# A change to a kernel

A Trainium2 kernel in raw Bass. Each change is traced through the code before it is run; then its result is given, and at the end why.

## The inputs

From the reference program:

~~~python
kernel_name = 'mk_gnn_ffn_d2_gnn_r32_d45c2d'
~~~

The reference program's inputs, by name, type and shape:

~~~text
x: float32 [256, 512]
src: int32 [4352]
dst: int32 [4352]
edge_type_32: int32 [4352]
edge_weight1: float32 [4352, 1]
L0_gnn_weight: float32 [512, 512]
L0_gnn_bias: float32 [512]
L0_ffn_gate_w: float32 [64, 512]
L0_ffn_gate_b: float32 [64]
L0_ffn_w1: float32 [64, 512, 256]
L0_ffn_w3: float32 [64, 512, 256]
L0_ffn_w2: float32 [64, 256, 512]
L1_gnn_bases: float32 [8, 512, 512]
L1_gnn_w_comp: float32 [32, 8]
L1_gnn_h_bias: float32 [512]
L1_ffn_W: float32 [8, 512, 512]
~~~

## The kernel

This version passes the check below. Parts that the changes do not touch are left out, as marked.

~~~python
import concourse.bass as bass
from concourse import mybir
from contextlib import ExitStack
def build(nc, x, src, dst, etype, ew, w0, bias0, gate_w, gate_b, w1, w3, w2, bases, w_comp, bias1, wf, out):
    fp32, bf16, i32, u32 = mybir.dt.float32, mybir.dt.bfloat16, mybir.dt.int32, mybir.dt.uint32
    f32r = mybir.dt.float32r
    ALU = mybir.AluOpType
    ACT = mybir.ActivationFunctionType
    AX = mybir.AxisListType.X
    P = 128
    N, D = x.shape
    T = N // P
    K = D // P
    EDGES = src.shape[0]
    EC = EDGES // P
    E, _, M = w1.shape
    MC = M // P
    R, B = w_comp.shape
    NBIN = wf.shape[0]
# ... lines 20 to 24 left out
    NRING = 4
    PR = 4
    ROUNDS = E // 2 // PR
    EDGE_ROUND = 1
    U = K * D
    NP = E // 2
    NOVMAX = 32
    NEG, TAKEN = -1.0e30, -3.0e30
    CELLS = N * N
    ROWS = CELLS + P
    table = nc.dram_tensor("cell_table", [ROWS, B], fp32, kind="Internal").ap()
    ctx = ExitStack()
    with ctx:
        def sb(name, shape, dt=fp32):
            return ctx.enter_context(nc.sbuf_tensor(name, shape, dt))
        def sem(name):
            return ctx.enter_context(nc.semaphore(name))
        raw = sb("raw", [P, NRING, U])
        raw2 = sb("raw2", [P, NRING, M * D // P])
        whi = sb("whi", [P, 2, U + M * D // P], f32r)
        wlo = sb("wlo", [P, 2, U + M * D // P], f32r)
        fr = sb("split_arena", [P, 6144], f32r)
        extra = sb("extra", [P, EDGES])
        areg = sb("areg", [P, EDGES])
# ... lines 49 to 52 left out
        ident = sb("ident", [P, P])
        before = sb("before", [P, P])
        onesb = sb("onesb", [P, 1], bf16)
        ones = sb("ones", [P, P])
        iota_n = sb("iota_n", [P, N], bf16)
        iota_w = sb("iota_w", [P, W])
        identb = sb("identb", [P, P], bf16)
# ... lines 60 to 81 left out
        csum_now = sb("csum_now", [P, B])
# ... lines 83 to 105 left out
        oincl = sb("oincl", [P, E])
        ov_e = sb("ov_e", [P, 1])
        ov_m = sb("ov_m", [P, 1])
        ov_k = sb("ov_k", [P, NOVMAX])
# ... lines 110 to 116 stand in the diff
        D1 = oneh[:, NH * N:2 * NH * N].rearrange("p (c n) -> p c n", n=N)
        eqb = extra[:, EDGES // 2:EDGES].bitcast(bf16).rearrange("p (c q) -> p c q", q=P)
        rel_v = raw[:, 1:4, :].rearrange("p a b -> p (a b)")[0:R, 0:EDGES]
        rel_i = rel_v.bitcast(i32)
        relh = rel_v.bitcast(bf16)[:, 0:EDGES]
        relh_c = relh.rearrange("r (p c) -> r c p", c=EC)
        keyrow = areg[:, :].rearrange("p (c q) -> p c q", q=P)
        eq = extra[:, 0:EDGES // 2].bitcast(bf16).rearrange("p (c q) -> p c q", q=P)
        atab = areg[:, 0:T * N * B].rearrange("p (t d b) -> p t d b", t=T, b=B)
        zero = pa[:, 0:ROWS * B // P // 8]
# ... lines 127 to 140 left out
        coef3 = pa[:, 1280:1280 + 3 * EC * B // 2].bitcast(bf16).rearrange("p (c i b) -> p c i b", c=EC, i=3)
# ... lines 142 to 147 left out
        yw = pa[:, 2560:3072]
        xg = fr[:, 0:2048].rearrange("p (u k q s) -> p u k q s", u=2, k=K, q=4)
        hiT = fr[:, 3072:3840].rearrange("p (h m s) -> p h m s", h=2, m=MC)
        PT = fr[:, 3840:4352].rearrange("p (u t s) -> p u t s", u=2, t=T)
# ... lines 152 to 157 stand in the diff
        ps = ctx.enter_context(nc.psum_tensor("ps", [P, 8, 512], fp32))
        s_x, s_w0, s_edges, s_ew, s_wc, s_rel = (sem(n) for n in (
            "x_loaded", "w0_loaded", "edges_loaded", "ew_loaded", "wcomp_loaded", "relations_loaded"))
        s_gate, s_gateb, s_b0, s_b1 = (sem(n) for n in ("gate_loaded", "gateb_loaded", "bias0_loaded", "bias1_loaded"))
        s_unit = [sem(f"unit{i}_loaded") for i in range(NRING)]
        s_two = [sem(f"w2_{i}_loaded") for i in range(NRING)]
        s_zeroset, s_zeroed, s_cellsum, s_scat, s_atab = (sem(n) for n in (
            "zero_set", "table_zeroed", "cell_sums_made", "scattered", "table_loaded"))
        s_const, s_dve, s_pool = sem("constants_made"), sem("dve_chain"), sem("pool_chain")
        s_key, s_onehot, s_keyrow, s_keyrow_sb, s_eq, s_relh = (sem(n) for n in (
            "key_made", "onehots_made", "keyrow_done", "keyrow_copied", "equalities_made", "relation_onehot_made"))
        s_coefps, s_coef, s_csps = sem("coef_product"), sem("coef_made"), sem("cellsum_product")
        s_adj, s_T0, s_T0sb, s_o0, s_h1, s_hT, s_hTsb = (sem(n) for n in (
            "adj_made", "adj_h_product", "adj_h_copied", "gcn_product", "h1_made", "hT_done", "hT_copied"))
        s_gT, s_gTsb, s_logit, s_score, s_sel, s_rank, s_route, s_ovtab = (sem(n) for n in (
            "gateT_done", "gateT_copied", "logits_done", "scores_made", "selected", "ranks_done", "routed", "overflow_listed"))
        s_P, s_xgp, s_xgh, s_xgl, s_PTp, s_PT = (sem(n) for n in (
            "onehot_made", "gather_done", "gathered_hi", "gathered_lo", "PT_product", "PT_copied"))
        s_uhi, s_ulo, s_uused, s_2hi, s_2lo, s_used = (sem(n) for n in (
            "unit_hi", "unit_lo", "units_used", "w2_hi", "w2_lo", "experts_used"))
        s_sg, s_hid, s_T, s_Th, s_Tl, s_gsp, s_gs = (sem(n) for n in (
            "silu_made", "hidden_made", "hidden_transposed", "hiddenT_hi", "hiddenT_lo", "slot_weight_product", "slot_weight"))
        s_yh, s_yl, s_comb, s_padded, s_h1st, s_rest, s_hb, s_ovd = (sem(n) for n in (
            "y_hi", "y_lo", "combined", "padding_zeroed", "thirds_act", "rests_pool", "h_thirds_made", "overflow_diag"))
# ... lines 182 to 187 stand in the diff
        o_w, o_P, o_xgp, o_xg, o_gs, o_PT, o_up, o_silu, o_hh, o_T, o_Tc, o_down, o_y, o_done = (
            sem("over_" + n) for n in ("loaded", "onehot", "gather", "xg_copied", "slot_weight", "PT_copied", "up",
                                       "silu", "hidden", "transposed", "hiddenT_copied", "down", "y_copied", "done"))
        s_h2, s_zp, s_zhi, s_zlo, s_h3, s_h3T, s_h3Tsb = (sem(n) for n in (
            "h2_made", "ah_product", "ah_hi", "ah_lo", "h3_made",
            "h3T_done", "h3T_copied"))
        s_mb, s_hm, s_mrow, s_fin, s_out = (sem(n) for n in (
# ... lines 195 to 197 left out
        def _(sp):
            sp.dma_start(xcur[:, :, :], x.rearrange("(t p) d -> p t d", p=P)).then_inc(s_x, 16)
            sp.dma_start(w0_sb, w0.rearrange("(p k) o -> p k o", k=K)).then_inc(s_w0, 16)
            def load_unit(slot, e):
                one = bass.ds(e, 1)
                sp.dma_start(raw[:, slot, 0:U // 2], w1[one].rearrange("a (p k) m -> p (a k m)", k=K)).then_inc(s_unit[slot], 16)
                sp.dma_start(raw[:, slot, U // 2:U], w3[one].rearrange("a (p k) m -> p (a k m)", k=K)).then_inc(s_unit[slot], 16)
            def load_two(slot, e):
                sp.dma_start(raw2[:, slot, :], w2[bass.ds(e, 1)].rearrange("a (p k) m -> p (a k m)", k=MC)).then_inc(s_two[slot], 16)
            def load_units(q, slot, free=None):
                for i in range(2):
                    if free is not None:
                        sp.wait_ge(s_ulo, 2 * free + 2 * i + 2)
                    load_unit(slot + i, 2 * q + i)
            def load_twos(q, slot, free=None):
                for i in range(2):
                    if free is not None:
                        sp.wait_ge(s_2lo, free + i + 1)
                    load_two(slot + i, 2 * q + i)
# ... lines 217 to 240 left out
            for b in range(B + NBIN):
                e = E + b
                of = bases[b] if b < B else wf[b - B]
                sp.wait_ge(s_ulo, 2 * (e - NRING) + 2)
                for half in range(2):
                    cols = slice(half * U // 2, (half + 1) * U // 2)
                    sp.dma_start(raw[:, e % NRING, cols],
                                 of.rearrange("(p k) o -> p (k o)", k=K)[:, cols]).then_inc(s_unit[e % NRING], 16)
# ... lines 249 to 253 left out
        def _(pool):
            gp = nc.gpsimd
            chain = [0]
            def link(ins):
                chain[0] += 1
                ins.then_inc(s_pool, 1)
                pool.wait_ge(s_pool, chain[0])
# ... lines 261 to 274 left out
            gp.tensor_copy(identb[:, :], ident[:, :]).then_inc(s_const, 1)
            gp.memset(zero, 0.0).then_inc(s_zeroset, 1)
            gp.memset(fr[:, 0:3840].bitcast(fp32), 0.0).then_inc(s_padded, 1)
# ... lines 278 to 283 left out
            gp.tensor_tensor(h_r, h[:, :, :], hb[:, 0], ALU.subtract).then_inc(s_rest, 1)
            pool.wait_ge(s_h1st, 2)
            gp.tensor_tensor(h_r, h_r, hb[:, 1], ALU.subtract).then_inc(s_rest, 1)
# ... lines 287 to 292 left out
            gp.tensor_tensor(eqb, eq, before[:, :].unsqueeze(1).to_broadcast([P, EC, P]),
                             ALU.mult).then_inc(s_eq, 1)
            def two_lo(e, b, slot):
                pool.wait_ge(s_2hi, e + 1)
                gp.tensor_tensor(wlo[:, b, U:], raw2[:, slot, :], whi[:, b, U:].bitcast(fp32), ALU.subtract).then_inc(s_2lo, 1)
            for e in range(4, 8):
                two_lo(e, e % 2, e % NRING)
# ... lines 300 to 302 left out
            link(gp.tensor_scalar(idxf[:, :], key[:, :], spare[:, 0:1], None, ALU.subtract))
            link(gp.tensor_tensor(idxf[:, :], idxf[:, :], isdup[:, :], ALU.mult))
            link(gp.tensor_tensor(idxf[:, :], key[:, :], idxf[:, :], ALU.subtract))
            link(gp.tensor_copy(idx[:, :], idxf[:, :]))
            def scatter(c, one):
                if not (isinstance(c, int) and c == 0):
                    pool.wait_ge(s_scat, 16 * c)
                gp.tensor_copy(idx_now[:, :], idx[:, one])
                gp.tensor_copy(csum_now[:, :], csum[:, one, :].rearrange("p c b -> p (c b)")).then_inc(s_now, 1)
                pool.wait_ge(s_now, c + 1)
# ... lines 313 to 339 stand in the diff
                if b >= 2:
                    pool.wait_ge(s_uused, E + B + b - 1)
                gp.tensor_tensor(zz[:, b % 2, 1], hT3[:, 1].bitcast(fp32),
                                 mrow[:, b, :].unsqueeze(1).to_broadcast([P, K, N]), ALU.mult).then_inc(s_hml, 1)
        @block.scalar
        def _(act):
            sc = nc.scalar
# ... lines 347 to 357 left out
            sc.activation(den[:, 0:1], ones[:, 0:1], ACT.Sigmoid)
            act.wait_ge(s_T0, 1)
            sc.copy(hT[:, :, :], ps[:, 6:8, :].rearrange("p a (k n) -> p (a k) n", k=2)).then_inc(s_T0sb, 1)
            act.wait_ge(s_gT, 1)
            sc.copy(gT[:, :, :], ps[:, 4, 0:K * E].rearrange("p (k e) -> p k e", k=K)).then_inc(s_gTsb, 1)
            for t in range(T):
                act.wait_ge(s_y0, t + 1)
                sc.copy(y0[:, t, :], ps[:, t, :]).then_inc(s_y0sb, 1)
            act.wait_ge(s_zeroset, 1)
            tz = table.rearrange("(p r) b -> p (r b)", p=P)
            q = ROWS * B // P // 8
            for i in range(8):
                act.dma_start(tz[:, i * q:(i + 1) * q], zero).then_inc(s_zeroed, 16)
            for e in range(2):
                act.wait_ge(s_unit[e], 32)
                for half in range(2):
                    c = slice(half * U // 2, (half + 1) * U // 2)
                    sc.copy(whi[:, e, c], raw[:, e, c]).then_inc(s_uhi, 1)
            for g in range((EC + 3) // 4):
                n = min(4, EC - 4 * g)
                act.wait_ge(s_keyrow, g + 1)
                sc.copy(areg[:, g * 512:g * 512 + n * P], ps[:, g % 2, 0:n * P]).then_inc(s_keyrow_sb, 1)
            act.wait_ge(s_h1, 1)
            sc.copy(hb[:, 0], h[:, :, :]).then_inc(s_h1st, 1)
            act.wait_ge(s_hT, 1)
            sc.copy(hT[:, 0:2, :], ps[:, 2, :].rearrange("p (k n) -> p k n", k=2)).then_inc(s_hTsb, 1)
# ... lines 384 to 387 left out
            sc.copy(hb[:, 1], h_r).then_inc(s_h1st, 1)
            act.wait_ge(s_rest, 2)
            sc.copy(hb[:, 2], h_r).then_inc(s_hb, 1)
            def early(p, n):
                return isinstance(p, int) and p < n
            def times(e, slot):
                return e // NRING + 1 if isinstance(e, int) else (e - slot) // NRING + 1
            def unit_hi(e, b, slot, fill, half):
                if half == 0:
                    act.wait_ge(s_unit[slot], 32 * (fill + 1))
                    if not early(e, 2):
                        act.wait_ge(s_uused, e - 1)
                c = slice(half * U // 2, (half + 1) * U // 2)
                sc.copy(whi[:, b, c], raw[:, slot, c]).then_inc(s_uhi, 1)
            def two_hi(e, b, slot, fill):
                act.wait_ge(s_two[slot], 16 * (fill + 1))
                if not early(e, 2):
                    act.wait_ge(s_used, e - 1)
                sc.copy(whi[:, b, U:], raw2[:, slot, :]).then_inc(s_2hi, 1)
            def gathered_hi(p, u):
                act.wait_ge(s_xgp, p + 1)
                sc.copy(xg[:, u, :, 0::3, :], ps[:, 0, :].rearrange("p (k i s) -> p k i s", k=K, i=2)).then_inc(s_xgh, 1)
            def y_hi(p):
                act.wait_ge(s_used, 2 * p + 2)
                sc.copy(yy[:, 0, :], ps[:, 4, :]).then_inc(s_yh, 1)
            def pair(p, j, r, last=False):
                u = j % 2
                at, nxt = 2 * u, 2 * (1 - u)
                fill = r * (PR // 2) + j // 2
                nfill = fill + u
                def cross(i):
# ... lines 419 to 433 stand in the diff
                act.wait_ge(s_T, p + 1)
                sc.copy(own_slots(hiT[:, 0]), ps[:, 1, 0:MC * P].rearrange("p (m i s) -> p m i s", m=MC, i=2)).then_inc(s_Th, 1)
                act.wait_ge(s_PTp, p + 1)
                sc.copy(PT[:, u], ps[:, 5, 0:T * P].rearrange("p (t s) -> p t s", t=T)).then_inc(s_PT, 1)
                two_hi(2 * p + 1, 1, at + 1, fill)
# ... lines 439 to 451 stand in the diff
            with act.If(nov > 0):
                with act.Fori(0, nov) as v:
                    act.wait_ge(o_xgp, v + 1)
                    sc.copy(xw, ps[:, 0, 0:K * W].rearrange("p (k s) -> p k s", k=K)).then_inc(o_xg, 1)
                    sc.copy(PTw[0:W, :], ps[0:W, 5, 0:T * P]).then_inc(o_PT, 1)
                    act.wait_ge(o_up, v + 1)
                    sc.activation(sg[0:W, :], ps[0:W, 2, 0:M], ACT.Silu).then_inc(o_silu, 1)
# ... lines 459 to 468 stand in the diff
                    act.wait_ge(s_uused, E + b - 1)
                sc.copy(zz[:, b % 2, 0], ps[:, 2 * (b % 2):2 * (b % 2) + 2, :].rearrange("p a (k n) -> p (a k) n", k=2)).then_inc(s_zhi, 1)
            links_hi(0)
# ... lines 472 to 477 stand in the diff
            for g in range(NBIN // 2):
                act.wait_ge(s_mrow, 2 * g + 2)
                sc.copy(mrow[:, 2 * g:2 * g + 2, :], ps[:, g, :].rearrange("p (b n) -> p b n", b=2)).then_inc(s_mrow_sb, 1)
            for b in range(B, B + NBIN):
                split_next(b)
        @block.vector
        def _(dve):
            v_ = nc.vector
            chain = [0]
            def link(ins):
                chain[0] += 1
                ins.then_inc(s_dve, 1)
                dve.wait_ge(s_dve, chain[0])
            def unit_lo(e, b, slot, half):
                c = slice(half * U // 2, (half + 1) * U // 2)
                dve.wait_ge(s_uhi, 2 * e + half + 1)
                v_.tensor_tensor(wlo[:, b, c], raw[:, slot, c], whi[:, b, c].bitcast(fp32), ALU.subtract).then_inc(s_ulo, 1)
            def rsqrt(out_, in_, add):
                link(v_.tensor_scalar(nw_v[:, :], in_, add, None, ALU.add))
                link(v_.tensor_scalar(nw_i[:, :], nw_v[:, :].bitcast(i32), 1, None, ALU.logical_shift_right))
                link(v_.tensor_scalar(out_.bitcast(i32), nw_i[:, :], -1.0, float(0x5F3759DF), ALU.mult, ALU.add))
                for _ in range(3):
                    link(v_.scalar_tensor_tensor(out=nw_t[:, :], in0=out_, scalar=-0.5, in1=nw_v[:, :],
                                                 op0=ALU.mult, op1=ALU.mult))
                    link(v_.tensor_tensor(nw_t[:, :], nw_t[:, :], out_, ALU.mult))
                    link(v_.scalar_tensor_tensor(out=out_, in0=nw_t[:, :], scalar=1.5, in1=out_,
                                                 op0=ALU.add, op1=ALU.mult))
# ... lines 505 to 519 left out
            v_.scalar_tensor_tensor(out=key[:, :], in0=srcf[:, :], scalar=float(N), in1=dstf[:, :],
                                    op0=ALU.mult, op1=ALU.add).then_inc(s_key, 1)
# ... lines 522 to 541 left out
            v_.tensor_copy(links[:, :, :], ps[:, 2:4, 0:N]).then_inc(s_lk, 1)
# ... lines 543 to 554 left out
            for t in range(T):
                v_.tensor_scalar(y0[:, t, :], y0[:, t, :], dinv[:, t:t + 1], None, ALU.mult).then_inc(s_y0d, 1)
# ... lines 557 to 572 left out
            v_.tensor_tensor(coef[:, :, :], ps[:, 5, 0:EC * B].rearrange("p (c b) -> p c b", b=B),
                             ew_sb[:, :].unsqueeze(2).to_broadcast([P, EC, B]), ALU.mult).then_inc(s_coef, 1)
# ... lines 575 to 603 left out
            link(v_.tensor_tensor(gw[:, :, :], scores[:, :, :], sel[:, :, :], ALU.mult))
            link(v_.tensor_reduce(den[:, :], gw[:, :, :], AX, ALU.add))
            link(v_.reciprocal(den[:, :], den[:, :]))
            for t in range(T):
                link(v_.tensor_scalar(gw[:, t, :], gw[:, t, :], den[:, t:t + 1], SCALE, ALU.mult, ALU.mult))
            dve.wait_ge(s_rank, 1)
            link(v_.scalar_tensor_tensor(out=rankm[:, :, :], in0=ps[:, 5, 0:T * E].rearrange("p (t e) -> p t e", t=T),
                                         scalar=1.0, in1=sel[:, :, :], op0=ALU.add, op1=ALU.mult))
            link(v_.tensor_scalar(rankm[:, :, :], rankm[:, :, :], -1.0, None, ALU.add))
            def early(p, n):
                return isinstance(p, int) and p < n
            iota_b = iota_w[:, :].unsqueeze(1).to_broadcast([P, 2, W])
            def make_onehots(p, u):
                if not early(p, 2):
                    dve.wait_ge(s_PTp, p - 1)
                for t in range(T):
                    ranks = rankm[:, t, bass.ds(2 * p, 2)].unsqueeze(2).to_broadcast([P, 2, W])
# ... lines 621 to 625 left out
            unit_lo(1, 1, 1, 1)
            link(v_.tensor_copy(gwb[:, :, :, 0], gw[:, :, :]))
            link(v_.tensor_tensor(gw_r[:, :, :], gw[:, :, :], gwb[:, :, :, 0], ALU.subtract))
            link(v_.tensor_copy(gwb[:, :, :, 1], gw_r[:, :, :]))
            link(v_.tensor_tensor(gw_r[:, :, :], gw_r[:, :, :], gwb[:, :, :, 1], ALU.subtract))
            v_.tensor_copy(gwb[:, :, :, 2], gw_r[:, :, :]).then_inc(s_route, 1)
            v_.tensor_copy(cnt[:, :], ps[:, 5, T * E:T * E + E]).then_inc(s_sel, 1)
            def two_lo(e, b, slot):
                dve.wait_ge(s_2hi, e + 1)
                v_.tensor_tensor(wlo[:, b, U:], raw2[:, slot, :], whi[:, b, U:].bitcast(fp32), ALU.subtract).then_inc(s_2lo, 1)
            def gathered_lo(p, u):
                dve.wait_ge(s_xgh, p + 1)
                v_.tensor_tensor(xg[:, u, :, 1:3, :], ps[:, 0, :].rearrange("p (k i s) -> p k i s", k=K, i=2),
                                 xg[:, u, :, 0::3, :].bitcast(fp32), ALU.subtract).then_inc(s_xgl, 1)
            def slot_weights(p):
                dve.wait_ge(s_gsp, p + 1)
                for i in range(2):
# ... lines 643 to 645 left out
            def y_lo(p):
                dve.wait_ge(s_yh, p + 1)
                v_.tensor_tensor(yy[:, 1, :], ps[:, 4, :], yy[:, 0, :].bitcast(fp32), ALU.subtract).then_inc(s_yl, 1)
            def pair(p, j, last=False, twos=False):
                u = j % 2
                at, nxt = 2 * u, 2 * (1 - u)
                def add_parts(i):
                    dve.wait_ge(s_cross, 2 * p + i + 1)
# ... lines 654 to 661 stand in the diff
                v_.scalar_tensor_tensor(out=hid, in0=act13[:, M:2 * M], scalar=gs[:, 0:1], in1=sg,
# ... lines 663 to 669 stand in the diff
                    y_lo(p - 1)
# ... lines 671 to 685 stand in the diff
                        make_onehots(p + 2, j % 2)
            def list_windows():
                dve.wait_ge(s_sel, 2)
                link(v_.tensor_scalar(ovc[:, :], cnt[:, :], float(W), None, ALU.is_gt))
                for q in range(2, N // W):
                    link(v_.scalar_tensor_tensor(out=ovc[:, :], in0=cnt[:, :], scalar=float(W * q), in1=ovc[:, :],
                                                 op0=ALU.is_gt, op1=ALU.add))
                link(v_.tensor_tensor_scan(out=oincl[:, :], data0=ones[:, 0:E], data1=ovc[:, :], initial=0.0,
                                           op0=ALU.mult, op1=ALU.add))
                link(v_.tensor_scalar(osel[:, :], oincl[:, :], pidx[:, 0:1], None, ALU.is_le))
                link(v_.tensor_reduce(ov_e[:, :], osel[:, :], AX, ALU.add))
                link(v_.tensor_tensor(osel[:, :], osel[:, :], ovc[:, :], ALU.mult))
                link(v_.tensor_reduce(ov_m[:, :], osel[:, :], AX, ALU.add))
                link(v_.tensor_tensor(ov_m[:, :], pidx[:, :], ov_m[:, :], ALU.subtract))
                link(v_.tensor_scalar(ov_m[:, :], ov_m[:, :], 1.0, float(W), ALU.add, ALU.mult))
                v_.tensor_scalar(ov_d[:, 0:NOVMAX], ident[:, 0:NOVMAX], ov_e[:, 0:1], None, ALU.mult)
                v_.tensor_scalar(ov_d[:, NOVMAX:], ident[:, 0:NOVMAX], ov_m[:, 0:1], None, ALU.mult).then_inc(s_ovd, 1)
                dve.wait_ge(s_coef, 1)
                link(v_.tensor_copy(coef3[:, :, 0, :], coef[:, :, :]))
                link(v_.tensor_tensor(coef[:, :, :], coef[:, :, :], coef3[:, :, 0, :], ALU.subtract))
                link(v_.tensor_copy(coef3[:, :, 1, :], coef[:, :, :]))
                link(v_.tensor_tensor(coef[:, :, :], coef[:, :, :], coef3[:, :, 1, :], ALU.subtract))
# ... lines 708 to 712 left out
            v_.tensor_copy(dup[:, :], ps[:, 5, EC * B:EC * (B + 1)])
            v_.tensor_copy(csum[:, :, :], ps[:, 5, 0:EC * B].rearrange("p (c b) -> p c b", b=B)).then_inc(s_cellsum, 1)
            o = EC * (B + 1)
            v_.tensor_copy(ov_i[:, 0:NOVMAX], ps[:, 5, o:o + NOVMAX])
            v_.tensor_copy(ov_k[:, :], ps[:, 5, o + NOVMAX:o + 2 * NOVMAX]).then_inc(o_done, 1)
            v_.tensor_copy(ov_i[:, NOVMAX:NOVMAX + 1], oincl[:, E - 1:E]).then_inc(s_ovtab, 1)
# ... lines 719 to 725 stand in the diff
            with dve.If(nov > 0):
                with dve.Fori(0, nov) as v:
                    e = dve.value_load(ov_i[0:1, bass.ds(v, 1)], min_val=0, max_val=E - 1)
                    for t in range(T):
                        last = v_.scalar_tensor_tensor(
                            out=Pb[:, 0, t, 0:W], in0=rankm[:, t, bass.ds(e, 1)].to_broadcast([P, W]),
                            scalar=ov_k[:, bass.ds(v, 1)], in1=iota_w[:, :], op0=ALU.subtract, op1=ALU.is_equal)
# ... lines 733 to 737 left out
                    v_.scalar_tensor_tensor(out=hid[0:W, :], in0=ps[0:W, 2, M:2 * M], scalar=gs[0:W, 0:1], in1=sg[0:W, :],
                                            op0=ALU.mult, op1=ALU.mult).then_inc(o_hh, 1)
# ... lines 740 to 742 left out
            dve.wait_ge(s_comb, NP)
            for t in range(T):
                link(v_.tensor_tensor(xcur[:, t, :], xcur[:, t, :], ps[:, 6 + t, :], ALU.add))
            norm_stats()
            for t in range(T):
# ... lines 748 to 760 stand in the diff
                                 zz[:, b % 2, 0].bitcast(fp32), ALU.subtract).then_inc(s_zlo, 1)
            links_lo(0)
# ... lines 763 to 771 stand in the diff
                last = v_.tensor_scalar(h[:, t, :], xcur[:, t, :], mv[:, t, 0:1], rstd[:, t:t + 1],
                                        ALU.subtract, ALU.mult)
            last.then_inc(s_h3, 1)
            dve.wait_ge(s_h3, 1)
            link(v_.memset(above[:, :, 0:1], 1.0))
# ... lines 777 to 788 stand in the diff
                             hT3[:, 0].bitcast(fp32), ALU.subtract).then_inc(s_h3Tsb, 1)
            dve.wait_ge(s_h3Tsb, 2)
            def masked(b, eng, ns, part, done):
                eng.wait_ge(s_mrow_sb, b // 2 + 1)
                if b >= 2:
                    eng.wait_ge(s_uused, E + B + b - 1)
# ... lines 795 to 806 stand in the diff
            mm = nc.tensor.matmul
            tr = nc.tensor.transpose
            def transpose_h(bank, done):
                for k in range(K):
                    for t in range(T):
                        o = (k % 2) * N + t * P
                        last = tr(ps[:, bank + k // 2, o:o + P], h[:, t, k::K], ident[:, :])
                last.then_inc(done, 1)
# ... lines 815 to 817 left out
            def count(c):
                pe.wait_ge(s_onehot, c + 1)
                for t in range(T):
                    last = mm(ps[:, 2 + t, 0:N], S1[:, c % NH, t * P:(t + 1) * P], D1[:, c % NH, :],
# ... lines 822 to 827 left out
            for t in range(T):
                for k in range(K):
                    last = mm(ps[:, t, :], hT[:, k, t * P:(t + 1) * P], w0_sb[:, k, :],
# ... lines 831 to 833 left out
            for k in range(K):
                last = tr(ps[:, 4, k * E:(k + 1) * E], gate_sb[:, k::K], ident[0:E, 0:E])
# ... lines 836 to 860 left out
            for t in range(T):
                for st in range(T):
                    pe.wait_ge(s_y0d, st + 1)
# ... lines 864 to 882 left out
            mm(ps[:, 5, 2 * E:3 * E], ones[:, :], sel[:, 0, :], start=True, stop=False)
            mm(ps[:, 5, 2 * E:3 * E], ones[:, :], sel[:, 1, :], start=False, stop=True).then_inc(s_rank, 1)
            def split_product(out_, pairs, n, start=True, stop=True):
                for k in range(n):
                    (xh, xl), (wh, wl) = pairs(k)
                    mm(out_, xh, wh, start=start and k == 0, stop=False, skip_group_check=True)
                    mm(out_, xh, wl, start=False, stop=False, skip_group_check=True)
                    last = mm(out_, xl, wh, start=False, stop=stop and k == n - 1, skip_group_check=True)
                return last
            def gather(p, u):
                pe.wait_ge(s_P, p + 1)
                for k in range(K):
                    for i in range(3):
                        for t in range(T):
                            last = mm(ps[:, 0, k * P:(k + 1) * P], hb[:, i, t, k::K], Pb[:, u, t, :],
                                      start=i == 0 and t == 0, stop=i == 2 and t == T - 1)
                last.then_inc(s_xgp, 1)
            def weights(p, u):
                for t in range(T):
                    last = mm(ps[:, 1, MC * P:MC * P + 6], Pb[:, u, t, :],
# ... lines 903 to 905 left out
            def units(b, half, c):
                return [w[:, b, 0:U].rearrange("p (a k m) -> p a k m", a=2, k=K)[:, :, c, :] for w in (whi, wlo)]
            def up(p, u, i):
                pe.wait_ge(s_ulo, 2 * (2 * p + i) + 2)
                for k in range(K):
                    tokens = xg[:, u, k, 2 * i:2 * i + 2, :].rearrange("p q s -> p (q s)")
                    for part, w in enumerate(units(i, 0, k)):
                        last = mm(ps[:, 2 + i, :], tokens, w, start=k == 0 and part == 0, stop=k == K - 1 and part == 1)
                last.then_inc(s_uused, 1)
            def down(p, i):
                pe.wait_ge(s_2lo, 2 * p + i + 1)
                cols = slice(i * W, i * W + P)
                split_product(ps[:, 4, :], lambda m: ([hiT[:, h_, m, cols] for h_ in range(2)],
                                                      [w[:, i, U + m * D:U + (m + 1) * D] for w in (whi, wlo)]),
                              MC, start=i == 0, stop=i == 1).then_inc(s_used, 1)
            def combine(p, u, start):
                pe.wait_ge(s_yl, p + 1)
                pe.wait_ge(s_PT, p + 1)
                for t in range(T):
                    for h_ in range(2):
                        last = mm(ps[:, 6 + t, :], PT[:, u, t, :], yy[:, h_, :], start=start and h_ == 0, stop=True,
                                  skip_group_check=True)
                last.then_inc(s_comb, 1)
            def round_(r, last=False):
                for j in range(PR):
                    p = r * PR + j
                    u = j % 2
                    first = isinstance(p, int) and p == 0
                    more = not (last and j == PR - 1)
                    pe.wait_ge(s_xgl, p + 1)
                    up(p, u, 0)
                    if not (isinstance(p, int) and p < 2):
                        combine(p - 2, u, isinstance(p, int) and p == 2)
# ... lines 939 to 965 left out
            pe.wait_ge(s_PT, PR * EDGE_ROUND)
# ... lines 967 to 972 left out
            mm(ps[:, 5, o:o + 2 * NOVMAX], ones[:, :], ov_d[:, :], start=True, stop=True).then_inc(s_csps, 1)
# ... lines 974 to 979 left out
            pe.wait_ge(s_Tl, NP)
# ... lines 981 to 985 left out
            with pe.If(nov > 0):
                with pe.Fori(0, nov) as v:
# ... lines 988 to 991 left out
                    for t in range(T):
                        mm(ps[0:W, 1, MC * P:MC * P + 3], Pb[:, 0, t, 0:W], gwb[:, t, one, :].rearrange("p e i -> p (e i)"),
                           start=t == 0, stop=t == T - 1, skip_group_check=True)
                    for k in range(K):
                        for i in range(3):
                            for t in range(T):
                                last = mm(ps[:, 0, k * W:(k + 1) * W], hb[:, i, t, k::K], Pb[:, 0, t, 0:W],
# ... lines 999 to 1002 left out
                    w13 = extra[:, 0:U].rearrange("p (a k m) -> p a k m", a=2, k=K)
                    for k in range(K):
                        last = mm(ps[0:W, 2, :], xw[:, k, :], w13[:, :, k, :], start=k == 0, stop=k == K - 1)
                    last.then_inc(o_up, 1)
                    pe.wait_ge(o_hh, v + 1)
                    for m in range(MC):
                        last = tr(ps[:, 1, m * P:(m + 1) * P], hid[:, m::MC], ident[:, :])
                    last.then_inc(o_T, 1)
                    pe.wait_ge(o_Tc, v + 1)
                    for m in range(MC):
                        last = mm(ps[0:W, 4, :], hw[:, m, :], extra[:, U + m * D:U + (m + 1) * D],
# ... lines 1014 to 1016 left out
                    for t in range(T):
                        last = mm(ps[:, 6 + t, :], PTw[0:W, t * P:(t + 1) * P], yw[0:W, :], start=False, stop=True,
                                  skip_group_check=True)
                    last.then_inc(o_done, 1)
            def unit_parts(e, k):
                return [w[:, e % 2, k * D:(k + 1) * D] for w in (whi, wlo)]
# ... lines 1023 to 1034 stand in the diff
                if b + 1 < B:
                    links_product(b + 1)
                pe.wait_ge(s_zlo, b + 1)
                pe.wait_ge(s_ulo, 2 * (E + b) + 2)
                for t in range(T):
# ... lines 1040 to 1053 stand in the diff
                pe.wait_ge(s_hml, b + 1)
                pe.wait_ge(s_ulo, 2 * (E + B + b) + 2)
                for t in range(T):
# ... lines 1057 to 1063 stand in the diff
def kernel(**inputs):
    import numpy as _np
    import concourse.bacc as _bacc
    from concourse import mybir as _mybir
# ... lines 1068 to 1079 left out
~~~

## The check

Each version is built for the chip and then run in the instruction-level simulator with its race detector on. The run must end, and the outputs must be finite and agree with the reference within bounds. A version can fail by a data race, a semaphore race, a deadlock, NaN or inf, wrong values, a read of memory that it has not written, or a refusal by the build. The simulator fills memory that was never written with NaN and refuses most reads of bytes that still belong to an earlier tile.

## Change 1, to the kernel above

~~~diff
--- before.py
+++ after.py
@@ -110,7 +110,7 @@
         ov_i = sb("ov_i", [P, NOVMAX + 1], i32)
         bins = sb("bins", [P, NBIN + 1])
         above = sb("above", [P, T, NBIN + 1])
-        binm = sb("binm", [P, T, NBIN])
+        binm = sb("binm", [P, T, NBIN], bf16)
         NH = EC // 2
         oneh = extra[:, 0:NH * N].bitcast(bf16)
         S1 = oneh[:, 0:NH * N].rearrange("p (c n) -> p c n", n=N)
@@ -152,6 +152,9 @@
         yy = fr[:, 4352:5376].rearrange("p (h d) -> p h d", h=2)
         zz = fr[:, 0:4096].rearrange("p (u h k n) -> p u h k n", u=2, h=2, k=K)
         mrow = extra[:, 0:NBIN * N].rearrange("p (b n) -> p b n", b=NBIN)
+        h2s = fr[:, 4096:6144].rearrange("p (h t d) -> p h t d", h=2, t=T)
+        def cells(w, b):
+            return w[:, b % 2, U:U + T * N].rearrange("p (t d) -> p t d", t=T)
         hT3 = fr[:, 4096:6144].rearrange("p (h k n) -> p h k n", h=2, k=K)
         def own_slots(blocks):
             return blocks.rearrange("p a (j s) -> p a j s", j=3)[:, :, 0::2, :]
@@ -182,6 +185,8 @@
         s_wcb = sem("wcomp_thirds_made")
         s_mrow_sb, s_hml, s_h0 = sem("mask_rows_copied"), sem("masked_lo_made"), sem("h0_made")
         s_now = sem("chunk_in_place")
+        s_ahi, s_alo, s_h2hi, s_h2lo, s_rel_out, s_bin_out = (sem(n) for n in (
+            "cells_hi", "cells_lo", "h2_hi", "h2_lo", "relational_sum_done", "binned_sum_done"))
         s_cross, s_sum = sem("second_rows_moved"), sem("parts_added")
         s_ohread, s_y0, s_y0sb, s_lk, s_lkT, s_y0d = (sem(n) for n in (
             "onehots_read", "xw_product", "xw_copied", "links_copied", "links_transposed", "xw_scaled"))
@@ -313,27 +318,25 @@
                 gp.tensor_tensor(waiter[:, :], spare[:, :], spare[:, :], ALU.add)
                 gp.indirect_dma_start(out=table, out_offset=bass.IndirectOffsetOnAxis(ap=idx_now[:, :], axis=0),
                                       in_=csum_now[:, :], in_offset=None, compute_op=ALU.add).then_inc(s_scat, 16)
-            CHUNKS = 6
-            FULL = EC // CHUNKS
+            CHUNKS = PR + 1
+            FULL = (EC - 1) // CHUNKS
             scatter(0, slice(0, 1))
             with pool.Fori(EDGE_ROUND, EDGE_ROUND + FULL) as r:
                 for j in range(PR):
-                    c = 1 + (r - EDGE_ROUND) * CHUNKS + 3 * (j // 2) + 2 * (j % 2)
+                    c = 1 + (r - EDGE_ROUND) * CHUNKS + (j + 1 if j else 0)
                     for i in range(2):
                         two_lo(2 * (r * PR + j) + i, i, 2 * (j % 2) + i)
-                        if i <= 1 - j % 2:
+                        if i == 0 or j == 0:
                             scatter(c + i, bass.ds(c + i, 1))
-            for r in range(EDGE_ROUND + FULL, ROUNDS):
-                for j in range(PR):
-                    for i in range(2):
-                        two_lo(2 * (r * PR + j) + i, i, 2 * (j % 2) + i)
-                    c = 1 + FULL * CHUNKS + (r - EDGE_ROUND - FULL) * PR + j
-                    if c < EC:
+            for p in range(PR * (EDGE_ROUND + FULL), NP - 1):
+                for i in range(2):
+                    two_lo(2 * p + i, i, 2 * (p % 2) + i)
+                    c = 1 + FULL * CHUNKS + p - PR * (EDGE_ROUND + FULL)
+                    if i == 0 and c < EC:
                         scatter(c, slice(c, c + 1))
-                    elif c == EC:
-                        pool.wait_ge(s_scat, 16 * EC)
-                        pool.dma_start(areg[:, 0:T * N * B].rearrange("p (t r) -> p t r", t=T),
-                                       table[0:CELLS, :].rearrange("(t p d) b -> p t (d b)", t=T, p=P)).then_inc(s_atab, 16)
+            pool.wait_ge(s_scat, 16 * EC)
+            pool.dma_start(areg[:, 0:T * N * B].rearrange("p (t r) -> p t r", t=T),
+                           table[0:CELLS, :].rearrange("(t p d) b -> p t (d b)", t=T, p=P)).then_inc(s_atab, 16)
             pool.wait_ge(s_h3Tsb, 2)
             for b in range(NBIN):
                 pool.wait_ge(s_mrow_sb, b // 2 + 1)
@@ -419,15 +422,17 @@
                     act.wait_ge(s_uused, 2 * p + i + 1)
                     sc.copy(act13[i * W:(i + 1) * W, :], ps[(1 - i) * W:(2 - i) * W, 2 + i, :]).then_inc(s_cross, 1)
                 cross(0)
-                unit_hi(2 * p + 2, 0, nxt, nfill, 0)
-                unit_hi(2 * p + 2, 0, nxt, nfill, 1)
+                if not last:
+                    unit_hi(2 * p + 2, 0, nxt, nfill, 0)
+                    unit_hi(2 * p + 2, 0, nxt, nfill, 1)
                 cross(1)
-                unit_hi(2 * p + 3, 1, nxt + 1, nfill, 0)
                 if not last:
+                    unit_hi(2 * p + 3, 1, nxt + 1, nfill, 0)
                     gathered_hi(p + 1, 1 - u)
                 act.wait_ge(s_sum, 2 * p + 2)
                 sc.activation(sg, act13[:, 0:M], ACT.Silu).then_inc(s_sg, 1)
-                unit_hi(2 * p + 3, 1, nxt + 1, nfill, 1)
+                if not last:
+                    unit_hi(2 * p + 3, 1, nxt + 1, nfill, 1)
                 two_hi(2 * p, 0, at, fill)
                 if not early(p, 1):
                     y_hi(p - 1)
@@ -439,13 +444,25 @@
             def round_(r, last=False):
                 for j in range(PR):
                     pair(r * PR + j, j, r, last and j == PR - 1)
+            def cells_hi(b):
+                if b >= 3:
+                    act.wait_ge(s_zp, b - 1)
+                sc.copy(cells(whi, b), atab[:, :, :, b]).then_inc(s_ahi, 1)
             act.wait_ge(s_padded, 1)
             gathered_hi(0, 0)
             round_(0)
             with act.Fori(1, ROUNDS - 1) as r:
                 round_(r)
             round_(ROUNDS - 1, last=True)
+            def unit_hi_late(e):
+                for half in range(2):
+                    unit_hi(e, e % 2, e % NRING, e // NRING, half)
+            unit_hi_late(E)
             y_hi(NP - 1)
+            unit_hi_late(E + 1)
+            act.wait_ge(s_atab, 16)
+            act.wait_ge(s_used, E)
+            cells_hi(1)
             act.wait_ge(s_ovtab, 1)
             nov = act.value_load(ov_i[0:1, NOVMAX:NOVMAX + 1], min_val=0, max_val=NOVMAX - 1)
             act.wait_ge(s_comb, NP)
@@ -459,10 +476,10 @@
                     act.wait_ge(o_T, v + 1)
                     sc.copy(hw, ps[:, 1, 0:MC * P].rearrange("p (m s) -> p m s", m=MC)[:, :, 0:W]).then_inc(o_Tc, 1)
             def split_next(b):
-                e = E + b + 2
                 if b + 2 < B + NBIN:
-                    for half in range(2):
-                        unit_hi(e, b % 2, e % NRING, e // NRING, half)
+                    unit_hi_late(E + b + 2)
+            act.wait_ge(s_h2, 1)
+            sc.copy(h2s[:, 0], h[:, :, :]).then_inc(s_h2hi, 1)
             def links_hi(b):
                 act.wait_ge(s_zp, b + 1)
                 if b >= 2:
@@ -472,6 +489,8 @@
             for b in range(B):
                 if b + 1 < B:
                     links_hi(b + 1)
+                if b + 2 < B:
+                    cells_hi(b + 2)
                 split_next(b)
             act.wait_ge(s_h3T, 1)
             sc.copy(hT3[:, 0], ps[:, 4:6, :].rearrange("p a (k n) -> p (a k) n", k=2)).then_inc(s_h3Tsb, 1)
@@ -654,8 +673,9 @@
                     rows = slice(i * W, (i + 1) * W)
                     v_.tensor_tensor(act13[rows, :], act13[rows, :], ps[rows, 2 + i, :], ALU.add).then_inc(s_sum, 1)
                 add_parts(0)
-                unit_lo(2 * p + 2, 0, nxt, 0)
-                unit_lo(2 * p + 2, 0, nxt, 1)
+                if not last:
+                    unit_lo(2 * p + 2, 0, nxt, 0)
+                    unit_lo(2 * p + 2, 0, nxt, 1)
                 add_parts(1)
                 dve.wait_ge(s_gs, p + 1)
                 dve.wait_ge(s_sg, p + 1)
@@ -663,7 +683,7 @@
                                         op0=ALU.mult, op1=ALU.mult).then_inc(s_hid, 1)
                 if not last:
                     gathered_lo(p + 1, 1 - u)
-                unit_lo(2 * p + 3, 1, nxt + 1, 0)
+                    unit_lo(2 * p + 3, 1, nxt + 1, 0)
                 if twos:
                     two_lo(2 * p, 0, at)
                 if not early(p, 1):
@@ -671,15 +691,15 @@
                 dve.wait_ge(s_Th, p + 1)
                 v_.tensor_tensor(own_slots(hiT[:, 1]), ps[:, 1, 0:MC * P].rearrange("p (m i s) -> p m i s", m=MC, i=2),
                                  own_slots(hiT[:, 0]).bitcast(fp32), ALU.subtract).then_inc(s_Tl, 1)
-                unit_lo(2 * p + 3, 1, nxt + 1, 1)
                 if not last:
+                    unit_lo(2 * p + 3, 1, nxt + 1, 1)
                     slot_weights(p + 1)
                 if twos:
                     two_lo(2 * p + 1, 1, at + 1)
             def round_(r, last=False):
                 for j in range(PR):
                     p = r * PR + j
-                    pair(p, j, last and j == PR - 1, twos=early(p, 2))
+                    pair(p, j, last and j == PR - 1, twos=early(p, 2) or (last and j == PR - 1))
                     if isinstance(p, int) and p == 1:
                         list_windows()
                     if not (last and j >= PR - 2):
@@ -719,7 +739,16 @@
             with dve.Fori(EDGE_ROUND, ROUNDS - 1) as r:
                 round_(r)
             round_(ROUNDS - 1, last=True)
+            def unit_lo_late(e):
+                for half in range(2):
+                    unit_lo(e, e % 2, e % NRING, half)
+            def cells_lo(b):
+                dve.wait_ge(s_ahi, b)
+                v_.tensor_tensor(cells(wlo, b), atab[:, :, :, b], cells(whi, b).bitcast(fp32), ALU.subtract).then_inc(s_alo, 1)
+            unit_lo_late(E)
             y_lo(NP - 1)
+            unit_lo_late(E + 1)
+            cells_lo(1)
             dve.wait_ge(s_ovtab, 1)
             nov = dve.value_load(ov_i[0:1, NOVMAX:NOVMAX + 1], min_val=0, max_val=NOVMAX - 1)
             dve.wait_ge(s_comb, NP)
@@ -748,13 +777,14 @@
                 last = v_.tensor_scalar(h[:, t, :], xcur[:, t, :], mv[:, t, 0:1], rstd[:, t:t + 1],
                                         ALU.subtract, ALU.mult)
             last.then_inc(s_h2, 1)
+            dve.wait_ge(s_h2hi, 1)
+            v_.tensor_tensor(h2s[:, 1], h[:, :, :], h2s[:, 0].bitcast(fp32), ALU.subtract).then_inc(s_h2lo, 1)
             dve.wait_ge(s_b1, 16)
             for t in range(T):
                 link(v_.tensor_tensor(xcur[:, t, :], xcur[:, t, :], bias1_sb[:, :], ALU.add))
             def split_next(b):
                 if b + 2 < B + NBIN:
-                    for half in range(2):
-                        unit_lo(E + b + 2, b % 2, (E + b + 2) % NRING, half)
+                    unit_lo_late(E + b + 2)
             def links_lo(b):
                 dve.wait_ge(s_zhi, b + 1)
                 v_.tensor_tensor(zz[:, b % 2, 1], ps[:, 2 * (b % 2):2 * (b % 2) + 2, :].rearrange("p a (k n) -> p (a k) n", k=2),
@@ -763,9 +793,12 @@
             for b in range(B):
                 if b + 1 < B:
                     links_lo(b + 1)
-                split_next(b)
-            dve.wait_ge(s_uused, E + B)
-            for t in range(T):
+                if b + 2 < B:
+                    cells_lo(b + 2)
+                if b + 1 < B:
+                    split_next(b)
+            for t in range(T):
+                dve.wait_ge(s_rel_out, t + 1)
                 link(v_.tensor_tensor(xcur[:, t, :], xcur[:, t, :], ps[:, 4 + t, :], ALU.add))
             norm_stats()
             for t in range(T):
@@ -777,12 +810,7 @@
             link(v_.memset(above[:, :, NBIN:NBIN + 1], 0.0))
             for t in range(T):
                 link(v_.tensor_scalar(above[:, t, 1:NBIN], bins[:, 1:NBIN], h[:, t, 0:1], None, ALU.is_lt))
-            link(v_.tensor_tensor(binm[:, :, :], above[:, :, 0:NBIN], above[:, :, 1:NBIN + 1], ALU.subtract))
-            for b in range(NBIN):
-                for t in range(T):
-                    last = v_.tensor_scalar(areg[:, (b * T + t) * P:(b * T + t + 1) * P], ident[:, :],
-                                            binm[:, t, b:b + 1], None, ALU.mult)
-            last.then_inc(s_mb, 1)
+            v_.tensor_tensor(binm[:, :, :], above[:, :, 0:NBIN], above[:, :, 1:NBIN + 1], ALU.subtract).then_inc(s_mb, 1)
             dve.wait_ge(s_h3T, 1)
             dve.wait_ge(s_h3Tsb, 1)
             v_.tensor_tensor(hT3[:, 1], ps[:, 4:6, :].rearrange("p a (k n) -> p (a k) n", k=2),
@@ -795,12 +823,13 @@
                 ns.tensor_tensor(zz[:, b % 2, part], hT3[:, part].bitcast(fp32),
                                  mrow[:, b, :].unsqueeze(1).to_broadcast([P, K, N]), ALU.mult).then_inc(done, 1)
             masked(0, dve, v_, 0, s_hm)
+            split_next(B - 1)
             for b in range(NBIN):
                 if b + 1 < NBIN:
                     masked(b + 1, dve, v_, 0, s_hm)
                 split_next(B + b)
-            dve.wait_ge(s_uused, E + B + NBIN)
-            for t in range(T):
+            for t in range(T):
+                dve.wait_ge(s_bin_out, t + 1)
                 v_.tensor_tensor(xcur[:, t, :], xcur[:, t, :], ps[:, 6 + t, :], ALU.add).then_inc(s_fin, 1)
         @block.tensor
         def _(pe):
@@ -1023,12 +1052,20 @@
             pe.wait_ge(s_h2, 1)
             pe.wait_ge(s_atab, 16)
             def links_product(b):
+                if b == 1:
+                    pe.wait_ge(s_h2lo, 1)
+                if b >= 1:
+                    pe.wait_ge(s_alo, b)
                 if b >= 2:
                     pe.wait_ge(s_zlo, b - 1)
                 for k in range(K):
-                    for st in range(T):
-                        last = mm(ps[:, 2 * (b % 2) + k // 2, (k % 2) * N:(k % 2 + 1) * N], h[:, st, k::K],
-                                  atab[:, st, :, b], start=st == 0, stop=st == T - 1)
+                    to = ps[:, 2 * (b % 2) + k // 2, (k % 2) * N:(k % 2 + 1) * N]
+                    if b == 0:
+                        for st in range(T):
+                            last = mm(to, h[:, st, k::K], atab[:, st, :, b], start=st == 0, stop=st == T - 1)
+                    else:
+                        last = split_product(to, lambda st: ([h2s[:, h_, st, k::K] for h_ in range(2)],
+                                                             [cells(w, b)[:, st, :] for w in (whi, wlo)]), T)
                 last.then_inc(s_zp, 1)
             links_product(0)
             for b in range(B):
@@ -1040,14 +1077,19 @@
                     last = split_product(ps[:, 4 + t, :],
                                          lambda k: ([zz[:, b % 2, h_, k, t * P:(t + 1) * P] for h_ in range(2)], unit_parts(b, k)),
                                          K, start=b == 0, stop=b == B - 1)
-                last.then_inc(s_uused, 1)
+                    if b == B - 1:
+                        last.then_inc(s_rel_out, 1)
+                if b < B - 1:
+                    last.then_inc(s_uused, 1)
+                else:
+                    mm(ps[:, 0, 0:1], identb[:, :], onesb[:, :], start=True, stop=True).then_inc(s_uused, 1)
             pe.wait_ge(s_h3, 1)
             transpose_h(4, s_h3T)
             pe.wait_ge(s_mb, 1)
             for b in range(NBIN):
                 for t in range(T):
-                    last = mm(ps[:, b // 2, (b % 2) * N + t * P:(b % 2) * N + (t + 1) * P], ones[:, :],
-                              areg[:, (b * T + t) * P:(b * T + t + 1) * P], start=True, stop=True)
+                    last = mm(ps[:, b // 2, (b % 2) * N + t * P:(b % 2) * N + (t + 1) * P],
+                              binm[:, t, b:b + 1].to_broadcast([P, P]), identb[:, :], start=True, stop=True)
                 last.then_inc(s_mrow, 1)
             for b in range(NBIN):
                 pe.wait_ge(s_hm, b + 1)
@@ -1057,7 +1099,10 @@
                     last = split_product(ps[:, 6 + t, :],
                                          lambda k: ([zz[:, b % 2, h_, k, t * P:(t + 1) * P] for h_ in range(2)], unit_parts(b, k)),
                                          K, start=b == 0, stop=b == NBIN - 1)
-                last.then_inc(s_uused, 1)
+                    if b == NBIN - 1:
+                        last.then_inc(s_bin_out, 1)
+                if b < NBIN - 1:
+                    last.then_inc(s_uused, 1)
 _INS = ["x", "src", "dst", "edge_type_32", "edge_weight1", "L0_gnn_weight", "L0_gnn_bias", "L0_ffn_gate_w",
         "L0_ffn_gate_b", "L0_ffn_w1", "L0_ffn_w3", "L0_ffn_w2", "L1_gnn_bases", "L1_gnn_w_comp",
         "L1_gnn_h_bias", "L1_ffn_W"]
~~~

### Trace

1. The diff, in order.
- `binm` becomes bf16.
- `h2s` is a view of `fr[:, 4096:6144]`. `cells` is a view of `whi`/`wlo` at columns U to U+T*N.
- Six new semaphores: `s_ahi`, `s_alo`, `s_h2hi`, `s_h2lo`, `s_rel_out`, `s_bin_out`.
- Pool: the scatter schedule becomes 5 chunks a round. `two_lo` stops before pair NP-1. The `atab` load moves after the loops.
- Scalar: units E and E+1 leave the last pair for `unit_hi_late`. `cells_hi` and the `h2s` hi copy are added.
- Vector: the same shift for `unit_lo`. `two_lo` of the last pair moves here. `cells_lo`, `h2s` lo and deferred `split_next(B - 1)` are added. The mask diagonals in `areg` go away.
- Tensor: split `links_product` for b>=1, a dummy matmul into bank 0, mask rows from a broadcast `binm`, and final increments on `s_rel_out`/`s_bin_out`.

2. Sizes. `mm(ps[:, t, :], ...)` and the views fit T=2, K=4, D=512, M=256, so U=2048 and the weight row is 3072 wide. `cells` takes 2048 to 2560, inside the w2 part. `h2s` needs 2*2*512=2048 elements and has exactly that. The old schedule is consistent with EC=34, E=64, ROUNDS=8, NP=32; these values are used below. `binm` shrinks, so space closes.

3. Scatter counts. FULL=(34-1)//5=6, and the loop runs r=1..6. At r=1, j=0 gives c=1,2; j=1 gives 3; j=2 gives 4; j=3 gives 5. At r=6 the chunks are 26..30. The tail is p=28,29,30; at i=0 these give c=31, 32 and 33, all below EC. All 34 chunks go once, in order, and `pool.wait_ge(s_scat, 16 * EC)` is 544. `two_lo` on Pool covers e=8..55 in the loop, then 56..61, with slots 2*(p%2)+i equal to e%4. This closes.

4. `two_lo` of e=62,63 is now on Vector through `twos=early(p, 2) or (last and j == PR - 1)`. Pair 31 has j=3, u=1, `at`=2, so slots 2 and 3 are right. The write to `wlo[:, 0, U:]` follows `s_2hi` >= 63, whose producer waits `s_used` >= 61, so down(30,0) has finished reading. Data is safe there.

5. `s_2lo` now changes owner twice: Vector e=0..3, Pool e=4..61, Vector e=62..63. The reader on Tensor is `pe.wait_ge(s_2lo, 2 * p + i + 1)`. Is each handover ordered?
First handover: Pool's e=4 needs `s_2hi` >= 5. Scalar's `two_hi(4)` is issued after `act.wait_ge(s_sum, 2 * p + 2)` at p=2. Those sums are Vector instructions behind `two_lo(3)` on that engine's strict FIFO (the Trainium skill, TensorE page, calls ACT/DVE strict FIFO). So e=3 has incremented before e=4 can. This handover closes.

6. Second handover: Pool e=61 against Vector e=62. Pool's e=61 starts after `two_hi(61)`, the last item of Scalar's pair 30. Vector's e=62 requires:
- `s_2hi` >= 63, where `two_hi(62)` waits `s_used` >= 61, i.e. down(30,0);
- down(30,0) waits `s_2lo` >= 61, met by e=0..60; e=61 is not included;
- `s_two` for slot 2, whose reuse waits on the lo part of e=58, not 61;
- `s_cross` >= 64 and `s_sg`, which need up(31,0) and up(31,1); their printed waits are `s_xgl` and `s_ulo`.
None of these waits on Pool's e=61. With 61 increments in, Vector's e=62 can supply the 62nd, and down(30,1), which waits for 62, could start while Pool is still writing `wlo[:, 1, U:]` for e=61.

7. Could another edge restore the order? If Tensor issued down(30,1) before up(31,1), Vector's e=62, behind `s_cross` >= 64, would come after it. Those lines (939 to 965) are left out. Printed evidence points the other way: in Scalar's pair the wait on `s_uused` for cross(1) precedes Silu, and only afterwards come `two_hi(2p)` with `s_used` >= 2p-1 and `y_hi(p - 1)` with `s_used` >= 2p. Vector's `two_lo(2 * p, 0, at)` also precedes `y_lo(p - 1)`, the printed item that needs down(30,1). So no printed wait closes the suspicion.

8. Late units. `unit_hi_late(E)` waits `s_uused` >= 63 (up(31,0) done) and `unit_hi_late(E+1)` waits 64. Raw slots 0 and 1 are refilled by the sync loop after `s_ulo` >= 2*(e-4)+2. Vector follows in the same e order. `cells_hi(1)` waits `s_atab` and `s_used` >= E, so no down reads the w2 part still. Pool reaches the `atab` load without needing Vector's e=62. No cycle.

9. Cells ring. `cells_hi(3)` waits `s_zp` >= 2, so product 1 has read buffer 1. `cells_hi(2)` uses buffer 0, which product 0 does not read. `cells_lo(b)` waits `s_ahi` >= b, and product b waits `s_alo` >= b. For b=0..7: Scalar does links_hi(b+1), cells_hi(b+2), split; Vector and Tensor follow the same order. `links_product(1)` needs `s_h2lo`, which precedes `links_lo(0)` on Vector. This closes.

10. `h2s` overlaps PT, `yy` and later `hT3`. Its first write follows `s_h2`, after `s_comb` >= NP. `hT3` is written after `s_h3T`, and those transposes follow every `links_product` on Tensor. The fp32 `h` is rewritten only after `s_rel_out`, by which time both `h2s` halves are made. This closes.

11. Output counts. `s_rel_out` fires at t=0 for bank 4 while Tensor goes to bank 5; Vector reads bank 4 only. The dummy goes to bank 0, whose last use, links 6, was read before `s_zlo` 7; it brings `s_uused` to E+8, which `unit_hi(E+9)` needs. The bin loop adds NBIN-1, and the highest `masked` wait is E+B+NBIN-2. `split_next(B - 1)` on Vector, delayed past `masked(0)`, keeps `s_ulo` in order. This closes.

12. Mask rows. The sum over k of binm[k]*ident[k,n] is binm[n] in every row, exact in bf16 for 0 and 1. The stationary operand has step 0, both operands are bf16 and the output is fp32 in one bank. `s_mb` is incremented by the instruction that writes `binm`. This closes.

13. Weighing. Values, capacity and the new rings hold. The one place left open is `s_2lo`: down(30,1)'s wait for 62 can be met by Pool's e=61 or by Vector's e=62, with no printed edge between them. The forecast is a semaphore race there, with the hidden Tensor order the main chance of passing.

Verdict before the run: it fails with a semaphore race (chance of passing: 37 in 100).

### Result

The version failed with a semaphore race.

~~~text
SemaphoreRace: DVE (I-2032) increments semaphore 160:w2_lo from 62 to 63 and is not ordered after PE (I-3750)'s wait for it >= 62, which can be met by Pool (I-584) (incremented it to 62) and also by this update: on hardware the wait may pass after either.
~~~

## Trying a fix

Step 6 found this: in the message, Pool's 61 -> 62 increment is e=61, DVE's 62 -> 63 is e=62, and PE's wait >= 62 is down(30,1). Repair: before its `two_lo(2 * p, 0, at)` in the last pair, Vector must wait for all 62 counted increments.

~~~diff
--- before.py
+++ after.py
@@ -686,4 +686,6 @@
                     unit_lo(2 * p + 3, 1, nxt + 1, 0)
                 if twos:
+                    if last:
+                        dve.wait_ge(s_2lo, 2 * p)
                     two_lo(2 * p, 0, at)
                 if not early(p, 1):
~~~

At p=31 the wait is for 62, so Vector's two increments are ordered after every increment that down(30,1) counts, and after those of smaller waits. Pool's e=61 needs Scalar's pair 30 and earlier scatters, none of which needs Vector's pair 31, so no cycle appears. The handover at e=4 is unchanged from the passing kernel. What remains is a fault in the late units or cells that this race hid; passing is likelier than not. Chance of passing: 80 in 100.

The patched version passed the check.

The run confirms that the added wait closes the handover and that no later fault shows in this check; the patched version was not run on a chip. The patch cures the fault. It gives up Vector's freedom to reach e=62 before Pool's e=61 is done, so Vector's later work in the last pair waits for Pool too. The same wait in Scalar ahead of `two_hi(62)` would be another place (not run), since Vector's e=62 waits for the `s_2hi` increment made there.

## Why change 1 failed

For a wait for at least a count, an increment that it did not count is safe when ordered after the wait or after the increments that it counted. Vector's increment for e=62 was ordered after neither: the message reports that it is not ordered after the wait and that either update can meet the wait, and step 6 finds no edge from Pool's e=61 to it. Before the change Pool made each increment from e=4 on, and its own order protected the count. On a chip, possible harm (not run): if Vector's e=62 comes first, `down(30, 1)` may read `wlo[:, 1, U:]` while Pool still writes it.

The trace in hindsight. The forecast was right, and step 6 decided it. On recount, Pool covers e=4..61, `two_hi(62)` waits for 61, and the chunks run 26..30 at r=6. Step 7 rested on the left-out Tensor order; the message settles that Vector's update is not ordered after the wait. Step 2 took EC=34 and E=64 by consistency, and the message's counts fit E=64. The patched version settles the other changed lines for this check only.

To carry over. When a change moves some increments of a counting semaphore to another engine, check each increment, moved or not, against every wait for at least a count that does not count it: it is safe when ordered after that wait or after the increments that the wait counts. Where neither holds, add one of the two orders, as the patch does with a wait for the earlier count, or give the new owner its own semaphore and have the readers wait on it.
